# Start-up rework: splitting the key-ring clearing across engines, giving the q/k/v weights their own load semaphore, and reordering the initial constants

A Trainium2 kernel in raw Bass, reviewed for correctness before it was run.

## The reference

~~~python
import numpy as np
import jax
import jax.numpy as jnp
def _softmax(x, axis=-1):
    return jax.nn.softmax(x, axis=axis)
def _gelu(x):
    return jax.nn.gelu(x, approximate=True)
def _silu(x):
    return jax.nn.silu(x)
def _sigmoid(x):
    return jax.nn.sigmoid(x)
def _layernorm(x, axis=-1, eps=1e-05):
    m = jnp.mean(x, axis=axis, keepdims=True)
    v = jnp.var(x, axis=axis, keepdims=True)
    return (x - m) / jnp.sqrt(v + eps)
def _scatter_add(tgt, idx, src, axis=0):
    return tgt.at[idx].add(src)
def _segment_sum(src, seg, n):
    return jax.ops.segment_sum(src, seg, n)
kernel_name = 'mk_seq_preln_d1_jaxref_r8_dd3721'
def setup_inputs(seed: int=0):
    np.random.seed(seed)
    _w = jnp.asarray
    def _L0_attn_setup():
        import jax, jax.numpy as jnp
        import numpy as np
        B, L, D_IN, D_OUT, H, WIN = (1, 256, 128, 128, 16, 64)
        D_H = D_OUT // H
        key = jax.random.key(seed)
        ks = jax.random.split(key, 5)
        s = 0.02
        return {'x': jax.random.normal(ks[0], (B, L, D_IN), dtype=jnp.float32), 'Wq': jax.random.normal(ks[1], (D_IN, D_OUT), dtype=jnp.float32) * s, 'Wk': jax.random.normal(ks[2], (D_IN, D_OUT), dtype=jnp.float32) * s, 'Wv': jax.random.normal(ks[3], (D_IN, D_OUT), dtype=jnp.float32) * s, 'Wo': jax.random.normal(ks[4], (D_OUT, D_IN), dtype=jnp.float32) * s}
    _L0_attn_in = _L0_attn_setup()
    def _L0_ffn_setup():
        import jax, jax.numpy as jnp
        import numpy as np
        TOP_K = 2
        CAPACITY_FACTOR = 1.0
        key = jax.random.key(seed)
        ks = jax.random.split(key, 4)
        sl, bs, hs, ffn, E = (256, 8, 128, 512, 8)
        x = jax.random.normal(ks[0], (sl, bs, hs), dtype=jnp.float32)
        w_router = jax.random.normal(ks[1], (hs, E), dtype=jnp.float32) * 0.02
        w1 = jax.random.normal(ks[2], (E, hs, ffn), dtype=jnp.float32) * 0.02
        w2 = jax.random.normal(ks[3], (E, ffn, hs), dtype=jnp.float32) * 0.02
        bias = jnp.zeros((1, 1, hs), dtype=jnp.float32)
        return {'x': x, 'w_router': w_router, 'w1': w1, 'w2': w2, 'bias': bias}
    _L0_ffn_in = _L0_ffn_setup()
    _d = {'L0_attn_x': _L0_attn_in['x'], 'L0_attn_Wq': _L0_attn_in['Wq'], 'L0_attn_Wk': _L0_attn_in['Wk'], 'L0_attn_Wv': _L0_attn_in['Wv'], 'L0_attn_Wo': _L0_attn_in['Wo'], 'L0_ffn_w_router': _L0_ffn_in['w_router'], 'L0_ffn_w1': _L0_ffn_in['w1'], 'L0_ffn_w2': _L0_ffn_in['w2'], 'L0_ffn_bias': _L0_ffn_in['bias']}
    _x0 = _d['L0_attn_x']
    _d['L0_attn_x'] = jax.random.normal(jax.random.fold_in(jax.random.key(seed), 1), (8, 1024, 128), dtype=_x0.dtype)
    del _x0
    return _d
def reference(L0_attn_x, L0_attn_Wq, L0_attn_Wk, L0_attn_Wv, L0_attn_Wo, L0_ffn_w_router, L0_ffn_w1, L0_ffn_w2, L0_ffn_bias):
    def _L0_attn_ref(x, Wq, Wk, Wv, Wo):
        import jax, jax.numpy as jnp
        import numpy as np
        B, L, D_IN, D_OUT, H, WIN = (1, 256, 128, 128, 16, 64)
        D_H = D_OUT // H
        Bx, Lx, _ = x.shape
        W = min(WIN, Lx)
        scale = D_H ** (-0.5)
        def split_heads(t):
            return t.reshape(Bx, Lx, H, D_H).transpose(0, 2, 1, 3)
        q = split_heads(x @ Wq)
        k = split_heads(x @ Wk)
        v = split_heads(x @ Wv)
        offsets = jnp.arange(W) - (W - 1)
        idx = jnp.arange(Lx)[:, None] + offsets[None, :]
        invalid = idx < 0
        idx = jnp.clip(idx, 0, Lx - 1)
        k_win = jnp.take(k, idx, axis=2)
        v_win = jnp.take(v, idx, axis=2)
        scores = jnp.einsum('bhld,bhlwd->bhlw', q, k_win) * scale
        scores = jnp.where(invalid[None, None, :, :], -jnp.inf, scores)
        attn = jax.nn.softmax(scores, axis=-1)
        ctx = jnp.einsum('bhlw,bhlwd->bhld', attn, v_win)
        ctx = ctx.transpose(0, 2, 1, 3).reshape(Bx, Lx, D_OUT)
        return ctx @ Wo
    def _L0_ffn_ref(x, w_router, w1, w2, bias):
        import jax, jax.numpy as jnp
        import numpy as np
        TOP_K = 2
        CAPACITY_FACTOR = 1.0
        sl, bs, hs = x.shape
        E = w_router.shape[1]
        xf = x.reshape(-1, hs)
        T = xf.shape[0]
        capacity = int(CAPACITY_FACTOR * TOP_K * T / E)
        scores = jax.nn.softmax(xf @ w_router, axis=-1)
        expert_weights, top_experts = jax.lax.top_k(scores, TOP_K)
        flat_e = top_experts.reshape(-1)
        flat_w = expert_weights.reshape(-1)
        N = flat_e.shape[0]
        order = jnp.argsort(flat_e, stable=True)
        bin_ids = flat_e[order]
        tpe = jnp.zeros((E,), jnp.int32).at[flat_e].add(1)
        starts = jnp.cumsum(tpe) - tpe
        offsets = jnp.arange(N) - starts[bin_ids]
        valid = offsets < capacity
        slot = jnp.where(valid, bin_ids * capacity + offsets, E * capacity)
        src = order // TOP_K
        xb = jnp.zeros((E * capacity + 1, hs), x.dtype).at[slot].set(xf[src])
        xb = xb[:-1].reshape(E, capacity, hs)
        h = jax.nn.gelu(jnp.einsum('ech,ehf->ecf', xb, w1))
        y = jnp.einsum('ecf,efh->ech', h, w2).reshape(E * capacity, hs)
        yv = jnp.where(valid[:, None], y[jnp.minimum(slot, E * capacity - 1)], 0.0)
        out = jnp.zeros((T, hs), x.dtype).at[src].add(flat_w[order][:, None] * yv)
        return out.reshape(sl, bs, hs) + bias
    x = L0_attn_x
    x = x + _L0_attn_ref(_layernorm(x, axis=-1), L0_attn_Wq, L0_attn_Wk, L0_attn_Wv, L0_attn_Wo)
    x = x + _L0_ffn_ref(_layernorm(x, axis=-1), L0_ffn_w_router, L0_ffn_w1, L0_ffn_w2, L0_ffn_bias)
    return x
_drawn_inputs = setup_inputs
def setup_inputs(seed=0):
    import zlib
    import numpy as np
    out = dict(_drawn_inputs(seed))
    spreads = {'L0_ffn_bias': (0.0, 0.1)}
    factors = {'L0_attn_Wq': 8.0,
     'L0_attn_Wk': 8.0,
     'L0_attn_Wv': 8.0,
     'L0_attn_Wo': 7.971,
     'L0_ffn_w_router': 5.303,
     'L0_ffn_w1': 4.756,
     'L0_ffn_w2': 4.689}
    for name, (base, spread) in spreads.items():
        noise = np.random.default_rng([zlib.crc32(name.encode()), seed]).standard_normal(out[name].shape)
        drawn = base * np.exp(spread * noise) if base else spread * noise
        out[name] = jnp.asarray(drawn.astype(out[name].dtype))
    for name, factor in factors.items():
        out[name] = (out[name] * factor).astype(out[name].dtype)
    return out
~~~

## The kernel before

This version passed the check below.

Parts that the change does not touch are left out, as marked.

~~~python
import concourse.bass as bass
from concourse import mybir
from contextlib import ExitStack
F32 = mybir.dt.float32
F32R = mybir.dt.float32r
BF16 = mybir.dt.bfloat16
I32 = mybir.dt.int32
U32 = mybir.dt.uint32
ALU = mybir.AluOpType
ACT = mybir.ActivationFunctionType
AX = mybir.AxisListType
BATCH, SEQ, D = 8, 1024, 128
H, DH, WIN = 16, 8, 64
E, TOPK, F = 8, 2, 512
T = BATCH * SEQ
CAP = TOPK * T // E
P = 128
NTILE = T // P
NPAIR = NTILE // 2
PAIRS_PER_SEQ = SEQ // (2 * P)
GROUP = SEQ // P
NGROUP = NTILE // GROUP
BLK = WIN
UNITS = 8
HP = H // 2
QUADS = 4
HQ = H // QUADS
VW = 2 * DH + 2
ROW = D + E + 1
SPP = CAP // P
LEAD = 3
FRONT = 4
NEG = -1.0e30
EPS = 1e-5
MAGIC = float(0x5F3759DF)
LOWEST = -104.0
FC = F // P
ROUTED_AT = PAIRS_PER_SEQ - 2
START = 2
CHUNKS = SPP // 4
ADDED = 16 * 4 * CHUNKS // 2
def moe_block_kernel(nc, x, wq, wk, wv, wo, w_router, w1, w2, bias, out):
    ctx = ExitStack()
    with ctx:
        def sb(name, shape, dt=F32):
            return ctx.enter_context(nc.sbuf_tensor(name, shape, dt))
        def sem(name):
            return ctx.enter_context(nc.semaphore(name))
        slots_dram = nc.dram_tensor("slots_dram", (E * CAP, ROW), F32, kind="Internal").ap()
        rows_sb = sb("rows_sb", [P, FRONT + NTILE, ROW])
        logits_sb = sb("logits_sb", [P, FRONT + NTILE, E])
        wq_sb = sb("wq_sb", [P, D])
        wk_sb = sb("wk_sb", [P, D])
        wv_sb = sb("wv_sb", [P, D])
        wo_sb = sb("wo_sb", [HP * DH, 2, D])
        wr_sb = sb("wr_sb", [P, E])
        bias_sb = sb("bias_sb", [P, D])
        ident = sb("ident", [P, P])
        headmask = sb("headmask", [P, H])
        quadmask = sb("quadmask", [P, 2, HQ])
        window = sb("window", [BLK, 3, P])
        before = sb("before", [P, P], BF16)
        ones = sb("ones", [P, P], BF16)
        erank = sb("erank", [P, E])
        eslot = sb("eslot", [P, E])
# ... lines 66 to 76 left out
        qT = sb("qT", [P, 2, 2, 2 * P])
        kT = sb("kT", [P, QUADS, 4 * PAIRS_PER_SEQ + 1, P])
        v_sb = sb("v_sb", [P, 2, 4, HP, VW])
        qbd = [[sb(f"qbd{s}{half}", [P, 2, HQ, BLK]) for half in range(2)] for s in range(2)]
        negmax = sb("negmax", [P, 4, 4])
        probs = sb("probs", [P, 4, 4, P])
        probsT = sb("probsT", [P, 2, 4, P])
        rden = sb("rden", [P, 2, 2 * HP])
        ctx_sb = sb("ctx_sb", [P, 2, 3 * HP, DH])
        ctxT = sb("ctxT", [HP * DH, 2, 2, 2, BLK])
        xbias = sb("xbias", [P, 2, 2, D])
        r_m = sb("r_m", [P, GROUP])
# ... lines 89 to 91 left out
        r_oh = sb("r_oh", [P, 2, GROUP, E])
        r_sel = sb("r_sel", [P, GROUP + 1, E], BF16)
        r_pos = sb("r_pos", [P, GROUP, E])
        r_cnt = sb("r_cnt", [P, E])
        send_rows = sb("send_rows", [P, GROUP, ROW])
        slot_id = sb("slot_id", [P, 2, GROUP], I32)
        w1_sb = sb("w1_sb", [P, 2, F])
        w2_sb = sb("w2_sb", [P, 2, FC, D])
        with nc.sbuf_tensor("empty_rows", [P, SPP, ROW], F32) as empty_rows:
# ... lines 101 to 105 left out
        with nc.sbuf_tensor("x_sb", [P, FRONT + NTILE + 2 * 3, D], F32) as x_sb:
            pass
        hT = sb("hT", [P, 2, FC, 4 * P])
        bank = [ctx.enter_context(nc.psum_tensor(f"bank{i}", [P, 512], F32)) for i in range(8)]
        scores = bank[0:4]
        pt_ps = bank[4]
        o_ps = bank[5:7]
        misc = bank[7]
        last_rows = rows_sb[:, FRONT + NTILE - GROUP:, :]
        last_normed = rows_sb[:, FRONT + NTILE - 2:, 0:D]
        COUNTS = 256
        CTX_T, ATT = 0, 256
        def ctx_view(s):
            return o_ps[s][:, 0:2 * HP * VW].rearrange("p (j c) -> p j c", c=VW)
        ld_w = sem("ld_w")
        ld_x = [sem(f"ld_x{i}") for i in range(2)]
        c_pool = sem("c_pool")
        ld_mask = sem("ld_mask")
        c_dve = sem("c_dve")
        dve_chain = sem("dve_chain")
        d_init = sem("d_init")
        s_xn = sem("s_xn")
        s_xn2 = sem("s_xn2")
        s_xnT = sem("s_xnT")
        s_xnT_sb = sem("s_xnT_sb")
        s_qk = sem("s_qk")
        s_q_sb = sem("s_q_sb")
# ... lines 133 to 188 left out
        def keys_out(copy, m, quads):
            for g in quads:
                q = slice(32 * g, 32 * g + 32)
                blocks = misc[q, 2 * P:4 * P].rearrange("p (t b j) -> p t b j", t=2, b=2)
                for odd in range(2):
                    windows = kT[q, g, bass.ds(m % PAIRS_PER_SEQ * 4 + odd, 4), odd * BLK:odd * BLK + BLK]
                    last = copy(windows.rearrange("p (t w) j -> p t w j", t=2),
                                blocks[:, :, odd, :].unsqueeze(2).to_broadcast([32, 2, 2, BLK]))
            return last
        @block.sync
        def _(sp):
            xr = x.rearrange("b (s p) d -> p (b s) d", p=P)
            sp.dma_start(x_sb[:, FRONT:FRONT + 16, :], xr[:, 0:16, :]).then_inc(ld_x[0], 16)
            for src, dst in ((wq, wq_sb), (wk, wk_sb), (wv, wv_sb), (w_router, wr_sb)):
                sp.dma_start(dst[:, :], src).then_inc(ld_w, 16)
            wo4 = wo.rearrange("(j two d) n -> two j d n", two=2, d=DH)
            for two in range(2):
                for j in range(HP):
                    sp.dma_start(wo_sb[j * DH:(j + 1) * DH, two, :], wo4[two, j]).then_inc(ld_w, 16)
            sp.dma_start(bias_sb[:, :], bias.rearrange("a b d -> (a b) d").to_broadcast([P, D])).then_inc(ld_w, 16)
            sp.dma_start(x_sb[:, FRONT + 16:FRONT + NTILE, :], xr[:, 16:NTILE, :]).then_inc(ld_x[1], 16)
            sp.wait_ge(c_pool, 20)
            for e in range(E):
                sp.dma_start(slots_dram[e * CAP:(e + 1) * CAP, :].rearrange("(p j) w -> p (j w)", p=P),
                             empty_rows[:, :, :].rearrange("p j w -> p (j w)")).then_inc(d_init, 16)
            sp.dma_start(out[T:T + CAP, :].rearrange("(p j) w -> p j w", p=P),
                         empty_rows[:, :, 0:D]).then_inc(d_init, 16)
            out_tiles = out[0:T, :].rearrange("(t p) d -> p t d", p=P)
            def keep_rows(n):
                sp.wait_ge(s_xn2, n + 1)
                sp.dma_start(rows_sb[:, bass.ds(2 * n, 2), 0:D], xn2[:, :, :]).then_inc(s_rows, 16)
            def stage(g, n):
                sp.wait_ge(s_rows, START + 16 * (n + 1))
                sp.sem_inc(s_turn_sp, 1)
                sp.wait_ge(s_slot, g + 1)
                sp.dma_start(send_rows[:, :, :],
                             rows_sb[:, bass.ds(FRONT + g * GROUP, GROUP), :]).then_inc(s_send, 16)
            def put_out(n):
                sp.wait_ge(s_xbias, n + 1)
                sp.dma_start(out_tiles[:, bass.ds(2 * n, 2), :],
                             xbias[:, bass.ds(n % 2, 1)].rearrange("p o s d -> p (o s) d")).then_inc(s_out, 16)
            def pair(n, g=None):
# ... lines 231 to 234 left out
            keep_rows(0)
            walk(sp, pair)
            put_out(NPAIR - 1)
            keep_rows(NPAIR)
# ... lines 239 to 241 left out
            def load_weights(e, r):
                sp.dma_start(w1_sb[:, r:r + 1, :], w1_e[:, bass.ds(e, 1), :]).then_inc(ld_e[r], 16)
                sp.dma_start(w2_sb[:, r:r + 1, :, :], w2_e[:, bass.ds(e, 1)]).then_inc(ld_e[r], 16)
            def load_slots(e, r):
                for c in range(CHUNKS):
                    sp.dma_start(xg[:, r:r + 1, 4 * c:4 * c + 4, :].rearrange("p o j w -> p o (j w)"),
                                 slots_e[:, bass.ds(e, 1), 4 * c * ROW:4 * (c + 1) * ROW]).then_inc(ld_g[r][c], 16)
            load_weights(0, 0)
            load_weights(1, 1)
            sp.wait_ge(s_out, START + 16 * NPAIR)
            sp.wait_ge(d_init, 16 * (E + 1))
            sp.wait_ge(s_scat, 16 * TOPK * NTILE)
            load_slots(0, 0)
            load_slots(1, 1)
            with sp.Fori(1, E // 2) as ee:
                for r in range(2):
                    sp.wait_ge(f_y, CHUNKS * (2 * ee - 1 + r))
                    sp.sem_inc(s_turn_sp, 1)
                    load_weights(2 * ee + r, r)
                    for i in range(2):
                        sp.wait_ge(f_add[i], ADDED * (2 * ee - 1 + r))
                        sp.sem_inc(s_turn_sp, 1)
                    load_slots(2 * ee + r, r)
        @block.gpsimd
        def _(pool):
            pool.memset(ident[:, :], 0.0).then_inc(c_pool, 1)
            pool.memset(headmask[:, :], 1.0).then_inc(c_pool, 1)
            pool.memset(window[:, :, :], 0.0).then_inc(c_pool, 1)
            pool.memset(before[:, :], 1.0).then_inc(c_pool, 1)
            pool.wait_ge(c_pool, 4)
            pool.affine_select(out=ident[:, :], in_=ident[:, :], compare_op=ALU.not_equal, fill=1.0, base=0,
                               pattern=[[-1, P]], channel_multiplier=1).then_inc(c_pool, 1)
            pool.affine_select(out=headmask[:, :], in_=headmask[:, :], compare_op=ALU.is_ge, fill=0.0, base=0,
                               pattern=[[-DH, H]], channel_multiplier=1).then_inc(c_pool, 1)
            pool.affine_select(out=before[:, :], in_=before[:, :], compare_op=ALU.is_gt, fill=0.0, base=0,
                               pattern=[[1, P]], channel_multiplier=-1).then_inc(c_pool, 1)
            pool.wait_ge(c_pool, 7)
            pool.affine_select(out=headmask[:, :], in_=headmask[:, :], compare_op=ALU.is_ge, fill=0.0,
                               base=DH - 1, pattern=[[DH, H]], channel_multiplier=-1).then_inc(c_pool, 1)
            for w, blk in enumerate((0, 1, 0)):
                own, other = slice(blk * BLK, blk * BLK + BLK), slice((1 - blk) * BLK, (1 - blk) * BLK + BLK)
                pool.affine_select(out=window[:, w, own], in_=window[:, w, own], compare_op=ALU.is_ge,
                                   fill=NEG, base=0, pattern=[[-1, BLK]], channel_multiplier=1).then_inc(c_pool, 1)
                pool.affine_select(out=window[:, w, other], in_=window[:, w, other], compare_op=ALU.is_gt,
                                   fill=NEG, base=0, pattern=[[1, BLK]], channel_multiplier=-1).then_inc(c_pool, 1)
            pool.wait_ge(c_pool, 14)
            pool.memset(window[:, 2, BLK:], NEG).then_inc(c_pool, 1)
            def late_constants():
                pool.memset(empty_rows[:, :, :], 0.0).then_inc(c_pool, 1)
                pool.iota(rows_sb[:, FRONT:FRONT + NTILE, ROW - 1].bitcast(I32), pattern=[[P, NTILE]], base=0,
                          channel_multiplier=1).then_inc(c_pool, 1)
                pool.iota(erank[:, :], pattern=[[-1, E]], base=E, channel_multiplier=0,
                          allow_small_or_imprecise_dtypes=True).then_inc(c_pool, 1)
                pool.iota(eslot[:, :], pattern=[[CAP, E]], base=0, channel_multiplier=0,
                          allow_small_or_imprecise_dtypes=True).then_inc(c_pool, 1)
                pool.wait_ge(c_pool, 19)
                pool.iota(empty_rows[:, :, ROW - 1].bitcast(I32), pattern=[[1, SPP]], base=T,
                          channel_multiplier=SPP).then_inc(c_pool, 1)
            def spread_queries(m, s):
                for half in range(2):
                    q = qT[:, half, bass.ds(m % 2, 1), s * P:(s + 1) * P].rearrange("p o (b q) -> p (o b) q", b=2)
                    heads = quadmask[:, half, :].unsqueeze(1).unsqueeze(3)
                    last = pool.tensor_tensor(out=qbd[s][half][:, :, :, :],
                                              in0=q.unsqueeze(2).to_broadcast([P, 2, HQ, BLK]),
                                              in1=heads.to_broadcast([P, 2, HQ, BLK]), op=ALU.mult)
                last.then_inc(s_qbd, 1)
            def send(rows, tiles):
                for j in tiles:
# ... lines 310 to 320 left out
                    pool.wait_ge(s_send, 16 * g + 16)
                    pool.sem_inc(s_turn_pool, 1)
                    send(send_rows, range(GROUP // 2))
                pool.wait_ge(s_scores, UNITS * n + 8)
                spread_queries(n + 1, 1)
            def leave(n):
                pool.wait_ge(s_x2, START + 2 * n + 2)
                pool.wait_ge(s_out, START + 16 * n)
                pool.tensor_tensor(out=xbias[:, bass.ds(n % 2, 1)].rearrange("p o s d -> p (o s) d"),
                                   in0=x_sb[:, bass.ds(2 * n + FRONT, 2), :],
                                   in1=bias_sb[:, :].unsqueeze(1).to_broadcast([P, 2, D]),
                                   op=ALU.add).then_inc(s_xbias, 1)
            pool.wait_ge(c_dve, 2)
            pool.wait_ge(s_q_sb, 1)
            spread_queries(0, 0)
            spread_queries(0, 1)
            late_constants()
            pool.wait_ge(ld_w, 16 * 21)
            pair(0)
            with pool.Fori(1, PAIRS_PER_SEQ) as n:
                pair(n)
                leave(n - 1)
            pool.wait_ge(d_init, 16 * (E + 1))
            with pool.Fori(1, BATCH) as b:
                for i in range(PAIRS_PER_SEQ):
                    n = b * PAIRS_PER_SEQ + i
                    pair(n, b - 1 if i == ROUTED_AT + 1 else None)
                    leave(n - 1)
                send(send_rows, range(GROUP // 2, GROUP))
                pool.wait_ge(s_scat, 16 * TOPK * GROUP * b)
# ... lines 351 to 367 left out
                            compute_op=ALU.add).then_inc(f_add[c % 2], 16)
                pool.wait_ge(f_add[0], ADDED * (2 * ee + r + 1))
                pool.sem_inc(s_turn_pool, 1)
                pool.wait_ge(f_add[1], ADDED * (2 * ee + r + 1))
                pool.sem_inc(f_added, 1)
            pool.wait_ge(s_out, START + 16 * NPAIR)
            with pool.Fori(0, E // 2) as ee:
                for r in range(2):
                    add_results(ee, r)
        @block.scalar
        def _(act):
            act.wait_ge(c_pool, 15)
            act.wait_ge(c_dve, 1)
            for g in range(QUADS):
                other = slice(BLK, P) if g < QUADS // 2 else slice(0, BLK)
                of_pairs = kT[other, g, 0:4 * PAIRS_PER_SEQ, :].rearrange("p (i b) j -> p i b j", b=2)
                for blk in range(2):
                    act.dma_start(of_pairs[:, 1 - blk:, blk, :],
                                  window[:, blk:blk + 1, :].to_broadcast([BLK, 2 * PAIRS_PER_SEQ - (1 - blk), P])
                                  ).then_inc(ld_mask, 16)
                act.dma_start(kT[other, g, 0, :], window[:, 2, :]).then_inc(ld_mask, 16)
            def query_key(m):
                act.wait_ge(s_qk, m + 1)
                for half in range(2):
                    f = slice(half * P // 2, (half + 1) * P // 2)
                    last = nc.scalar.activation(qT[f, half, bass.ds(m % 2, 1), :].rearrange("p o q -> p (o q)"),
                                                misc[f, 0:2 * P], ACT.Copy, scale=float(DH) ** -0.5)
                last.then_inc(s_q_sb, 1)
                keys_out(nc.scalar.copy, m, range(QUADS // 2)).then_inc(s_k01_sb, 1)
            def values(m):
                act.wait_ge(s_v, m + 1)
                low, high = slice(0, BLK), slice(BLK, P)
                def put(half, ring, windows, t):
                    v = v_sb[half, bass.ds(ring, 1), windows, :, 0:2 * DH].rearrange("p o w j c -> p (o w) j c")
                    tile = misc[half, t * P:(t + 1) * P].rearrange("p (j c) -> p j c", j=HP).unsqueeze(1)
                    return nc.scalar.activation(v, tile.to_broadcast([BLK, windows.stop - windows.start, HP, 2 * DH]),
                                                ACT.Copy)
                put(low, m % 2, slice(0, 2), 0)
# ... lines 406 to 409 left out
            def exps(n, k):
                act.wait_ge(s_max, UNITS * n + k + 1)
                for c in range(4):
                    last = nc.scalar.activation(probs[:, k % 4, c, :], scores[k % 4][:, c * P:(c + 1) * P], ACT.Exp,
                                                bias=negmax[:, k % 4, c:c + 1])
                last.then_inc(s_exp, 1)
            def context_T(n, s):
                act.wait_ge(s_ctxT, 2 * n + s + 1)
                nc.scalar.activation(ctxT[:, s, :, :, :],
                                     o_ps[s][0:HP * DH, CTX_T:CTX_T + 2 * P].rearrange(
                                         "p (b h q) -> p h b q", b=2, h=2), ACT.Copy).then_inc(s_ctxT_sb, 1)
            def router_T(n):
                act.wait_ge(s_xn2T, START + n + 1)
                nc.scalar.activation(xn2T[:, :], misc[:, 0:2 * P], ACT.Copy).then_inc(s_xn2T_sb, 1)
            def gate_exps(g):
                act.wait_ge(s_shift, g + 1)
                nc.scalar.activation(r_ex[:, :, :], r_sh[:, :, :], ACT.Exp).then_inc(s_rexp, 1)
            def pair(n, g=None, first=False):
# ... lines 428 to 432 left out
                    if k == 1 and not first:
                        context_T(n - 1, 1)
                    if k == 1:
                        query_key(n + 1)
                    if k == 3:
                        values(n + 1)
                    if k == 3 and g is not None:
                        gate_exps(g)
                    if k == 5:
                        router_T(n)
                    if k == 6:
                        context_T(n, 0)
            act.wait_ge(c_dve, 2)
            query_key(0)
            values(0)
            for k in range(LEAD):
                exps(0, k)
            pair(0, first=True)
            walk(act, pair)
            context_T(NPAIR - 1, 1)
            router_T(NPAIR)
            router_T(NPAIR + 1)
            gate_exps(NGROUP - 1)
            def slots_hi(q, c):
                act.wait_ge(f_xT, q + 1)
                nc.scalar.activation(xT_hl[:, c % 2, 0, :], pt_ps[:, :], ACT.Copy).then_inc(f_xT_hi, 1)
            def experts(ee, last=False):
                for c in range(2 * CHUNKS):
                    q = ee * 2 * CHUNKS + c
                    for f in range(FC):
                        act.wait_ge(f_h, q * FC + f + 1)
                        nc.scalar.activation(hT[:, c % 2, f, :], bank[f][:, :], ACT.Gelu_apprx_tanh).then_inc(f_gelu, 1)
                    if not (last and c == 2 * CHUNKS - 1):
                        slots_hi(q + 1, c + 1)
            slots_hi(0, 0)
            with act.Fori(0, E // 2 - 1) as ee:
                experts(ee)
            experts(E // 2 - 1, last=True)
        @block.vector
        def _(dve):
# ... lines 473 to 480 left out
            def norms(chain, first, second, steps, normed=xn2):
                tiles = [x_sb[:, bass.ds(2 * a + FRONT + s, 1), :].rearrange("p o d -> p (o d)")
                         for a in (first, second) if a is not None for s in range(2)]
                w = len(tiles)
                v, y, a = veps[:, 0:w], rs_y[:, 0:w], rs_a[:, 0:w]
                mean, diff = meanvar[:, 0:w, 0], meanvar[:, 0:w, 1]
                for step in steps:
# ... lines 488 to 518 left out
                    else:
                        i = 0
                        for which, dst, done in ((first, xn, s_xn), (second, normed, s_xn2)):
                            if which is None:
                                continue
                            for s in range(2):
                                last = nc.vector.tensor_scalar(dst[:, s, :], tiles[i], meanvar[:, i, 0:1],
                                                               rs_y[:, i:i + 1], ALU.subtract, ALU.mult)
                                i += 1
                            last.then_inc(done, 1)
            ALL = range(16)
            def prep_T(m):
                dve.wait_ge(s_xnT, m + 1)
                nc.vector.tensor_copy(xnT[:, :], misc[:, 0:2 * P]).then_inc(s_xnT_sb, 1)
            def keys(m):
                dve.wait_ge(s_q_sb, m + 1)
                keys_out(nc.vector.tensor_copy, m, range(QUADS // 2, QUADS)).then_inc(s_k23_sb, 1)
            def score_max(n, k):
                dve.wait_ge(s_scores, UNITS * n + k + 1)
# ... lines 538 to 583 left out
            def shift(chain, g, part):
                lg = logits_sb[:, bass.ds(FRONT + g * GROUP, GROUP), :]
                if part == 0:
                    chain.mark(nc.vector.tensor_reduce(r_m[:, :], lg, AX.X, ALU.max))
# ... lines 588 to 596 left out
            def gates(chain, g, part):
                if part == 0:
                    chain.wait()
                    nc.vector.tensor_tensor(out=r_sel[:, 0:GROUP, :], in0=r_oh[:, 0, :, :], in1=r_oh[:, 1, :, :],
                                            op=ALU.add).then_inc(s_sel, 1)
                    dve.wait_ge(s_rexp, g + 1)
# ... lines 603 to 606 left out
                else:
                    chain.wait()
                    nc.vector.tensor_tensor(out=rows_sb[:, bass.ds(FRONT + g * GROUP, GROUP), D:D + E], in0=r_ex[:, :, :],
                                            in1=r_m[:, :].unsqueeze(2).to_broadcast([P, GROUP, E]), op=ALU.mult)
            def positions(chain, g, part):
                if part == 0:
                    dve.wait_ge(s_pos, g + 1)
                    pos = misc[:, COUNTS:COUNTS + (GROUP + 1) * E].rearrange("p (t e) -> p t e", e=E)
                    chain.mark(nc.vector.tensor_tensor(out=r_pos[:, :, :], in0=pos[:, 0:GROUP, :],
                                                       in1=r_cnt[:, :].unsqueeze(1).to_broadcast([P, GROUP, E]),
                                                       op=ALU.add))
                    chain.wait()
                    chain.mark(nc.vector.tensor_tensor(out=r_cnt[:, :], in0=pos[:, GROUP, :], in1=r_cnt[:, :],
                                                       op=ALU.add))
                    return
# ... lines 622 to 647 left out
                elif at == 2:
                    for part in ("others", "largest", "equal"):
                        pick(chain, 1, part)
                elif at == 3:
                    for part in ("ranks", "first", "mark"):
                        pick(chain, 1, part)
                elif at == 4:
                    for part in range(3):
                        gates(chain, g, part)
                elif at == 7:
                    for part in range(6):
                        positions(chain, g, part)
            nc.vector.memset(x_sb[:, 0:FRONT, :], 0.0)
            nc.vector.memset(x_sb[:, FRONT + NTILE:, :], 0.0)
            nc.vector.memset(kT[:, :, :, :], 0.0)
            nc.vector.memset(ones[:, :], 1.0)
            nc.vector.memset(ctx_sb[:, :, 2 * HP:, :], 0.0)
            nc.vector.memset(v_sb[:, :, :, :, 2 * DH:], 1.0)
            nc.vector.memset(v_sb[BLK:, 0, 0, :, 0:2 * DH], 0.0)
            nc.vector.memset(r_sel[:, GROUP, :], 0.0)
            nc.vector.memset(r_cnt[:, :], 0.0).then_inc(c_dve, 1)
            for i, free in enumerate((s_x2, s_xn2T, s_lg_sb, s_pt_sb, s_rows, s_out, s_sent, f_added)):
                nc.vector.memset(scratch[:, i:i + 1], 0.0).then_inc(free, START)
            nc.vector.memset(scratch[:, 15:16], 0.0).then_inc(f_y_sb, 2)
            dve.wait_ge(c_dve, 1)
            chain = Chain(0)
            dve.wait_ge(ld_x[0], 16)
            norms(chain, 0, None, ALL)
            dve.wait_ge(c_pool, 8)
            for half in range(2):
                f, other = (slice(h * BLK, (h + 1) * BLK) for h in (half, 1 - half))
                nc.vector.tensor_reduce(quadmask[f, half, :], headmask[f, :].rearrange("p (g h) -> p h g", g=QUADS),
                                        AX.X, ALU.add)
                nc.vector.memset(quadmask[other, half, :], 1.0)
                one_hot = ident[other, other].unsqueeze(1).to_broadcast([BLK, 8, BLK])
                last = nc.vector.tensor_copy(qT[other, half, :, :].rearrange("p r (b q) -> p (r b) q", q=BLK), one_hot)
            last.then_inc(c_dve, 1)
            prep_T(0)
            keys(0)
            dve.wait_ge(s_xnT, 1)
            norms(chain, 1, None, ALL)
            for k in range(LEAD):
                score_max(0, k)
            norms(chain, 2, -2, range(8))
            PRE = chain.steps
            PRE -= 1
            PER, ROUTE_STEPS = 15 + 2, 2 + 10 + 2 + 6
            def norm_step(chain, n, slot):
                if slot >= 8:
                    norms(chain, n + 3, n - 1, (slot - 8,))
                else:
                    norms(chain, n + 2, n - 2, (slot + 8,))
            def pair(n, g=None, first=False):
                chain = Chain(n * PER + PRE + ROUTE_STEPS * pair.routed + (1 if first else 0))
                for k in range(UNITS):
                    probs_T(n, k)
                    if k == 1:
                        prep_T(n + 1)
                    if k == 4:
                        dve.wait_ge(s_x2, START + 2 * n)
# ... lines 708 to 723 left out
                    if k == 5:
                        normalise(chain, n, 0)
                    if g is not None:
                        route(chain, g, k)
                    if k == 7:
                        logits(n)
                        residual(n, 0)
                assert chain.steps == (PER if not first else PER - 1) + (0 if g is None else ROUTE_STEPS)
            pair.routed = 0
            pair(0, first=True)
            pair(1)
            dve.wait_ge(ld_x[1], 16)
            dve.wait_ge(c_pool, 20)
            with dve.Fori(2, PAIRS_PER_SEQ) as n:
                pair(n)
            with dve.Fori(1, BATCH) as b:
                pair.routed = b - 1
                with dve.Fori(0, ROUTED_AT) as i:
                    pair(b * PAIRS_PER_SEQ + i)
                pair(b * PAIRS_PER_SEQ + ROUTED_AT, b - 1)
                pair.routed = b
                pair(b * PAIRS_PER_SEQ + ROUTED_AT + 1)
            chain = Chain(NPAIR * PER + PRE + ROUTE_STEPS * (BATCH - 1))
            normalise(chain, NPAIR - 1, 1)
            dve.wait_ge(s_xn2T, START + NPAIR)
# ... lines 749 to 804 left out
        def _(pe):
            mm = nc.tensor.matmul
            def prep_T(m):
                pe.wait_ge(s_xn, m + 1)
                for s in range(2):
                    last = nc.tensor.transpose(misc[:, s * P:(s + 1) * P], xn[:, s, :], ident[:, :])
                last.then_inc(s_xnT, 1)
            def query_key(m):
                pe.wait_ge(s_xnT_sb, m + 1)
                mm(misc[:, 0:2 * P], wq_sb[:, :], xnT[:, :], start=True, stop=True)
                mm(misc[:, 2 * P:4 * P], wk_sb[:, :], xnT[:, :], start=True, stop=True).then_inc(s_qk, 1)
            def values(m):
                pe.wait_ge(s_k01_sb, m + 1)
                pe.wait_ge(s_k23_sb, m + 1)
                for t in range(2):
                    last = mm(misc[:, t * P:(t + 1) * P], xnT[:, t * P:(t + 1) * P], wv_sb[:, :], start=True, stop=True)
                last.then_inc(s_v, 1)
            def score(m, k):
                s, blk, half = k // 4, (k // 2) % 2, k % 2
                if k % 4 == 0:
                    pe.wait_ge(s_qbd, 2 * m + s + 1)
# ... lines 826 to 828 left out
                for c in range(4):
                    j = 4 * half + c
                    h = 2 * j % HQ
                    keys = kT[:, 2 * j // HQ, bass.ds(m % PAIRS_PER_SEQ * 4 + 2 * s + blk, 1), :]
                    last = mm(scores[k % 4][:, c * P:(c + 1) * P],
                              qbd[s][half][:, blk, h:h + 2, :].rearrange("p h q -> p (h q)"),
                              keys.rearrange("p o j -> p (o j)"), start=True, stop=True)
                last.then_inc(s_scores, 1)
# ... lines 837 to 842 left out
            def weighted(n, k):
                s, blk, half = k // 4, (k // 2) % 2, k % 2
                pe.wait_ge(s_pt_sb, START + UNITS * n + k + 1)
                if k == 0:
# ... lines 847 to 849 left out
                for c in range(4):
                    j = 4 * half + c
                    v = v_sb[:, bass.ds(n % 2, 1), 2 * s + blk, j, 0:2 * DH + 1].rearrange("p o c -> p (o c)")
                    last = mm(ctx_view(s)[:, blk * HP + j, 0:2 * DH + 1], probsT[:, k % 2, c, :], v, start=True, stop=True)
                last.then_inc(s_pv, 1)
            def context_T(n, s):
                pe.wait_ge(s_ctx, 2 * n + s + 1)
                for blk in range(2):
                    last = nc.tensor.transpose(o_ps[s][:, CTX_T + blk * P:CTX_T + (blk + 1) * P],
                                               ctx_sb[:, s, blk * HP:(blk + 2) * HP, :].rearrange("p j d -> p (j d)"),
                                               ident[:, :])
                last.then_inc(s_ctxT, 1)
# ... lines 862 to 866 left out
                last.then_inc(s_att, 1)
            def router_T(n, normed=xn2):
                pe.wait_ge(s_xn2, n + 1)
                for s in range(2):
                    last = nc.tensor.transpose(misc[:, s * P:(s + 1) * P], normed[:, s, :], ident[:, :])
                last.then_inc(s_xn2T, 1)
            def router(n):
                for s in range(2):
                    last = mm(misc[:, s * E:(s + 1) * E], xn2T[:, s * P:(s + 1) * P], wr_sb[:, :], start=True, stop=True)
                last.then_inc(s_lg, 1)
            pe.wait_ge(c_pool, 5)
            prep_T(0)
            pe.wait_ge(ld_w, 16 * 21)
            query_key(0)
            values(0)
            pe.wait_ge(c_dve, 2)
            pe.wait_ge(ld_mask, 16 * 3 * QUADS)
            for k in range(LEAD):
                score(0, k)
            pe.wait_ge(s_v_sb, 1)
            def counts(g):
                pe.wait_ge(s_sel, g + 1)
                sel = r_sel[:, :, :].rearrange("p t e -> p (t e)")
                W = (GROUP + 1) * E
                mm(misc[:, COUNTS:COUNTS + W], before[:, :], sel, start=True, stop=False)
                for back in range(1, GROUP + 1):
                    last = mm(misc[:, COUNTS + back * E:COUNTS + W], ones[:, :], sel[:, 0:W - back * E], start=False, stop=(back == GROUP))
                last.then_inc(s_pos, 1)
            def pair(n, g=None, first=False):
                for k in range(UNITS):
# ... lines 897 to 905 left out
                    if k == 0:
                        pe.wait_ge(s_lg_sb, START + n)
                        prep_T(n + 1)
                    if k == 1:
                        if not first:
# ... lines 911 to 916 left out
                    if k == 5:
                        pe.wait_ge(s_v_sb, n + 2)
                        router_T(n)
                    if k == 6:
                        context_T(n, 0)
                        pe.wait_ge(s_xn2T_sb, n + 1)
                        if g is not None:
                            counts(g)
                        router(n)
                    if k == 7:
                        project(n, 0)
            pair(0, first=True)
            pe.wait_ge(c_pool, 20)
            walk(pe, pair)
            weighted(NPAIR - 1, UNITS - 1)
            context_T(NPAIR - 1, 1)
            project(NPAIR - 1, 1)
            pe.wait_ge(s_lg_sb, START + NPAIR)
            router_T(NPAIR)
            pe.wait_ge(s_xn2T_sb, NPAIR + 1)
            router(NPAIR)
            pe.wait_ge(s_lg_sb, START + NPAIR + 1)
            router_T(NPAIR + 1, last_normed)
            pe.wait_ge(s_xn2T_sb, NPAIR + 2)
            router(NPAIR + 1)
            pe.wait_ge(s_lg_sb, START + NPAIR + 2)
            counts(NGROUP - 1)
            PARTS = ((0, 0), (0, 1), (1, 0))
# ... lines 945 to 992 left out
_INS = ["L0_attn_x", "L0_attn_Wq", "L0_attn_Wk", "L0_attn_Wv", "L0_attn_Wo", "L0_ffn_w_router",
        "L0_ffn_w1", "L0_ffn_w2", "L0_ffn_bias"]
def kernel(**inputs):
# ... lines 996 to 1001 left out
    for name in _INS:
        a = _np.ascontiguousarray(inputs[name])
        arrays[f"in_{name}"] = a
        args.append(nc.dram_tensor(f"in_{name}", a.shape, _mybir.dt.from_np(a.dtype), kind="ExternalInput").ap())
    out = nc.dram_tensor("out_0", (T + CAP, D), _mybir.dt.float32, kind="ExternalOutput").ap()
# ... lines 1007 to 1010 left out
~~~

## The change

The change shortens the path from launch to the first attention scores. The Q, K and V weights get their own semaphore, so the first projections no longer wait for the router, output and bias loads. The clearing of `kT` is cut down and split between GpSimd (quads 0 and 1) and VectorE (the idle rows of quads 2 and 3, and window 0 of their key rows). The VectorE memsets of `x_sb`, `ones`, `ctx_sb`, `v_sb`, `r_sel` and `r_cnt` move behind the first normalisation and the first transpose copy, and the `c_dve` and `c_pool` thresholds are renumbered to match.

~~~diff
--- before.py
+++ after.py
@@ -116,8 +116,9 @@
         COUNTS = 256
         CTX_T, ATT = 0, 256
         def ctx_view(s):
             return o_ps[s][:, 0:2 * HP * VW].rearrange("p (j c) -> p j c", c=VW)
+        ld_qkv = sem("ld_qkv")
         ld_w = sem("ld_w")
         ld_x = [sem(f"ld_x{i}") for i in range(2)]
         c_pool = sem("c_pool")
         ld_mask = sem("ld_mask")
@@ -198,17 +199,18 @@
         @block.sync
         def _(sp):
             xr = x.rearrange("b (s p) d -> p (b s) d", p=P)
             sp.dma_start(x_sb[:, FRONT:FRONT + 16, :], xr[:, 0:16, :]).then_inc(ld_x[0], 16)
-            for src, dst in ((wq, wq_sb), (wk, wk_sb), (wv, wv_sb), (w_router, wr_sb)):
-                sp.dma_start(dst[:, :], src).then_inc(ld_w, 16)
+            for src, dst in ((wq, wq_sb), (wk, wk_sb), (wv, wv_sb)):
+                sp.dma_start(dst[:, :], src).then_inc(ld_qkv, 16)
+            sp.dma_start(wr_sb[:, :], w_router).then_inc(ld_w, 16)
             wo4 = wo.rearrange("(j two d) n -> two j d n", two=2, d=DH)
             for two in range(2):
                 for j in range(HP):
                     sp.dma_start(wo_sb[j * DH:(j + 1) * DH, two, :], wo4[two, j]).then_inc(ld_w, 16)
             sp.dma_start(bias_sb[:, :], bias.rearrange("a b d -> (a b) d").to_broadcast([P, D])).then_inc(ld_w, 16)
             sp.dma_start(x_sb[:, FRONT + 16:FRONT + NTILE, :], xr[:, 16:NTILE, :]).then_inc(ld_x[1], 16)
-            sp.wait_ge(c_pool, 20)
+            sp.wait_ge(c_pool, 21)
             for e in range(E):
                 sp.dma_start(slots_dram[e * CAP:(e + 1) * CAP, :].rearrange("(p j) w -> p (j w)", p=P),
                              empty_rows[:, :, :].rearrange("p j w -> p (j w)")).then_inc(d_init, 16)
             sp.dma_start(out[T:T + CAP, :].rearrange("(p j) w -> p j w", p=P),
@@ -285,17 +287,18 @@
                 pool.affine_select(out=window[:, w, other], in_=window[:, w, other], compare_op=ALU.is_gt,
                                    fill=NEG, base=0, pattern=[[1, BLK]], channel_multiplier=-1).then_inc(c_pool, 1)
             pool.wait_ge(c_pool, 14)
             pool.memset(window[:, 2, BLK:], NEG).then_inc(c_pool, 1)
+            pool.memset(kT[:, 0:2, :, :], 0.0).then_inc(c_pool, 1)
             def late_constants():
                 pool.memset(empty_rows[:, :, :], 0.0).then_inc(c_pool, 1)
                 pool.iota(rows_sb[:, FRONT:FRONT + NTILE, ROW - 1].bitcast(I32), pattern=[[P, NTILE]], base=0,
                           channel_multiplier=1).then_inc(c_pool, 1)
                 pool.iota(erank[:, :], pattern=[[-1, E]], base=E, channel_multiplier=0,
                           allow_small_or_imprecise_dtypes=True).then_inc(c_pool, 1)
                 pool.iota(eslot[:, :], pattern=[[CAP, E]], base=0, channel_multiplier=0,
                           allow_small_or_imprecise_dtypes=True).then_inc(c_pool, 1)
-                pool.wait_ge(c_pool, 19)
+                pool.wait_ge(c_pool, 20)
                 pool.iota(empty_rows[:, :, ROW - 1].bitcast(I32), pattern=[[1, SPP]], base=T,
                           channel_multiplier=SPP).then_inc(c_pool, 1)
             def spread_queries(m, s):
                 for half in range(2):
@@ -329,14 +332,14 @@
                 pool.tensor_tensor(out=xbias[:, bass.ds(n % 2, 1)].rearrange("p o s d -> p (o s) d"),
                                    in0=x_sb[:, bass.ds(2 * n + FRONT, 2), :],
                                    in1=bias_sb[:, :].unsqueeze(1).to_broadcast([P, 2, D]),
                                    op=ALU.add).then_inc(s_xbias, 1)
-            pool.wait_ge(c_dve, 2)
+            pool.wait_ge(c_dve, 1)
             pool.wait_ge(s_q_sb, 1)
             spread_queries(0, 0)
             spread_queries(0, 1)
             late_constants()
-            pool.wait_ge(ld_w, 16 * 21)
+            pool.wait_ge(ld_w, 16 * 18)
             pair(0)
             with pool.Fori(1, PAIRS_PER_SEQ) as n:
                 pair(n)
                 leave(n - 1)
@@ -376,10 +379,11 @@
                     add_results(ee, r)
         @block.scalar
         def _(act):
             act.wait_ge(c_pool, 15)
-            act.wait_ge(c_dve, 1)
-            for g in range(QUADS):
+            for g in (2, 3, 0, 1):
+                if g == 0:
+                    act.wait_ge(c_pool, 16)
                 other = slice(BLK, P) if g < QUADS // 2 else slice(0, BLK)
                 of_pairs = kT[other, g, 0:4 * PAIRS_PER_SEQ, :].rearrange("p (i b) j -> p i b j", b=2)
                 for blk in range(2):
                     act.dma_start(of_pairs[:, 1 - blk:, blk, :],
@@ -441,9 +445,8 @@
                     if k == 5:
                         router_T(n)
                     if k == 6:
                         context_T(n, 0)
-            act.wait_ge(c_dve, 2)
             query_key(0)
             values(0)
             for k in range(LEAD):
                 exps(0, k)
@@ -656,21 +659,15 @@
                         gates(chain, g, part)
                 elif at == 7:
                     for part in range(6):
                         positions(chain, g, part)
-            nc.vector.memset(x_sb[:, 0:FRONT, :], 0.0)
-            nc.vector.memset(x_sb[:, FRONT + NTILE:, :], 0.0)
-            nc.vector.memset(kT[:, :, :, :], 0.0)
-            nc.vector.memset(ones[:, :], 1.0)
-            nc.vector.memset(ctx_sb[:, :, 2 * HP:, :], 0.0)
-            nc.vector.memset(v_sb[:, :, :, :, 2 * DH:], 1.0)
-            nc.vector.memset(v_sb[BLK:, 0, 0, :, 0:2 * DH], 0.0)
-            nc.vector.memset(r_sel[:, GROUP, :], 0.0)
-            nc.vector.memset(r_cnt[:, :], 0.0).then_inc(c_dve, 1)
+            nc.vector.memset(kT[96:128, 2, :, :], 0.0)
+            nc.vector.memset(kT[64:96, 3, :, :], 0.0)
+            nc.vector.memset(kT[64:96, 2, 0, :], 0.0)
+            nc.vector.memset(kT[96:128, 3, 0, :], 0.0)
             for i, free in enumerate((s_x2, s_xn2T, s_lg_sb, s_pt_sb, s_rows, s_out, s_sent, f_added)):
                 nc.vector.memset(scratch[:, i:i + 1], 0.0).then_inc(free, START)
             nc.vector.memset(scratch[:, 15:16], 0.0).then_inc(f_y_sb, 2)
-            dve.wait_ge(c_dve, 1)
             chain = Chain(0)
             dve.wait_ge(ld_x[0], 16)
             norms(chain, 0, None, ALL)
             dve.wait_ge(c_pool, 8)
@@ -680,10 +677,20 @@
                                         AX.X, ALU.add)
                 nc.vector.memset(quadmask[other, half, :], 1.0)
                 one_hot = ident[other, other].unsqueeze(1).to_broadcast([BLK, 8, BLK])
                 last = nc.vector.tensor_copy(qT[other, half, :, :].rearrange("p r (b q) -> p (r b) q", q=BLK), one_hot)
+                if half == 0:
+                    prep_T(0)
             last.then_inc(c_dve, 1)
-            prep_T(0)
+            nc.vector.memset(x_sb[:, 0:FRONT, :], 0.0)
+            nc.vector.memset(x_sb[:, FRONT + NTILE:, :], 0.0)
+            nc.vector.memset(ones[:, :], 1.0)
+            nc.vector.memset(ctx_sb[:, :, 2 * HP:, :], 0.0)
+            nc.vector.memset(v_sb[:, :, :, :, 2 * DH:], 1.0)
+            nc.vector.memset(v_sb[BLK:, 0, 0, :, 0:2 * DH], 0.0)
+            nc.vector.memset(r_sel[:, GROUP, :], 0.0)
+            nc.vector.memset(r_cnt[:, :], 0.0).then_inc(c_dve, 1)
+            dve.wait_ge(c_dve, 2)
             keys(0)
             dve.wait_ge(s_xnT, 1)
             norms(chain, 1, None, ALL)
             for k in range(LEAD):
@@ -732,9 +739,9 @@
             pair.routed = 0
             pair(0, first=True)
             pair(1)
             dve.wait_ge(ld_x[1], 16)
-            dve.wait_ge(c_pool, 20)
+            dve.wait_ge(c_pool, 21)
             with dve.Fori(2, PAIRS_PER_SEQ) as n:
                 pair(n)
             with dve.Fori(1, BATCH) as b:
                 pair.routed = b - 1
@@ -875,13 +882,14 @@
                     last = mm(misc[:, s * E:(s + 1) * E], xn2T[:, s * P:(s + 1) * P], wr_sb[:, :], start=True, stop=True)
                 last.then_inc(s_lg, 1)
             pe.wait_ge(c_pool, 5)
             prep_T(0)
-            pe.wait_ge(ld_w, 16 * 21)
+            pe.wait_ge(ld_qkv, 16 * 3)
             query_key(0)
             values(0)
             pe.wait_ge(c_dve, 2)
             pe.wait_ge(ld_mask, 16 * 3 * QUADS)
+            pe.wait_ge(ld_w, 16 * 18)
             for k in range(LEAD):
                 score(0, k)
             pe.wait_ge(s_v_sb, 1)
             def counts(g):
@@ -925,9 +933,9 @@
                         router(n)
                     if k == 7:
                         project(n, 0)
             pair(0, first=True)
-            pe.wait_ge(c_pool, 20)
+            pe.wait_ge(c_pool, 21)
             walk(pe, pair)
             weighted(NPAIR - 1, UNITS - 1)
             context_T(NPAIR - 1, 1)
             project(NPAIR - 1, 1)
~~~

## The check

The check is the build for the chip, then a run in the instruction-level simulator with its race detector on. The run must end, and the outputs must be finite and agree with the reference within bounds. The ways it can end:

A. it passes
B. a data race: two accesses to the same memory (SBUF, PSUM or DRAM) that nothing orders, a PSUM bank conflict among them
C. a semaphore race: a wait that different increments can meet, or an increment or clear that is not ordered with a wait and can change what the wait sees
D. deadlock or hang: instructions wait on each other for ever, whether the build finds the cycle, the simulator stops, or the run times out
E. NaN or inf turns up in an output or on the way
F. wrong values: finite, but they differ from the reference by more than the check allows
G. a read of memory that was never written or still holds another tile's data, or an access out of bounds
H. the build refuses the kernel: no space, an operand or instruction that the hardware rules do not allow, or a check of the builder such as low-precision accumulation
I. the chip stops the program with an error

## The review, before the run

**Coverage of `kT`, now that it is no longer cleared whole.** This is the riskiest part. It has 17 windows per quad, and `score` reads index `m % 4 * 4 + 2 * s + blk`, at most 15, over all 128 partitions.
- Quads 0 and 1 are cleared completely by `pool.memset(kT[:, 0:2, :, :], 0.0)`.
- In quads 2 and 3, partitions 0–63 receive masks. `blk=1` covers windows 1,3,…,15, `blk=0` covers 2,…,14, and a third DMA covers window 0.
- The idle 32 partitions are `kT[96:128, 2]` and `kT[64:96, 3]`, and both are cleared.
- The key partitions are filled by `keys_out`. Even blocks go to windows 4m'..4m'+3, columns 0–63. Odd blocks go to 4m'+1..4m'+4, columns 64–127.
- Of the windows that `score` reads, only window 0, columns 64–127, is never filled with keys. The two `[..., 0, :]` memsets cover it.
- Window 4 takes its odd half from pair 0, before pair 1 reads it. Mask rows of window 16 stay unwritten and are never read.

**Order on `kT`.**
- ACT passes `act.wait_ge(c_pool, 16)` before the DMAs into quads 0 and 1, and therefore before its own `keys_out` on them. Increment 15 is the `window` memset and 16 is the `kT` memset, in Pool order.
- The earlier DMAs for quads 2 and 3 touch partitions 0–63. The VectorE memsets touch 64–127, so nothing overlaps.
- VectorE's `keys(0)` follows `dve.wait_ge(c_dve, 2)`, which covers its memsets.
- PE waits for `c_dve` 2 and for `ld_mask` 192 = 16·3·4.

**`c_dve` renumbered.** Value 1 now means quadmask and the one-hot part of `qT`; 2 means the memsets.
- Pool needs only 1 plus `s_q_sb` for `spread_queries`. The half-0 copy precedes the half-1 copy that carries the increment.
- PE and VectorE wait for 2.

**ACT no longer waits on `c_dve`.** This deserves the least trust.
- `query_key(0)` can run beside the half-1 one-hot copy. ACT writes `qT[0:64, 0]` and `qT[64:128, 1]`; VectorE writes `qT[64:128, 0]` and `qT[0:64, 1]`. These are disjoint.
- `values(0)` writes `v_sb` columns 0–15, while VectorE sets columns 16–17 and zeroes window 0 of ring 0 in the high half.
- Those memsets precede `keys(0)`. PE `values` waits `s_k23_sb`, and ACT waits `s_v`. The order is transitive, so interleaved strides cannot be flagged, and the later overwrite of the zeroed window is ordered too.

**Counts.**
- `c_pool`: 4+3+1+6+1 = 15, then `kT` 16, then four constants reach 20 (`pool.wait_ge(c_pool, 20)`), then 21. SP, VectorE and PE all wait 21. The waits for 5 and 8 keep their meaning.
- `ld_qkv`: three DMAs, 48. `ld_w`: router 1 + `wo` 16 + bias 1 = 18. Both waits match.
- PE waits `ld_w` before any `router` or `project`; Pool waits it before `leave` uses `bias_sb`.
- `chain.steps` is unchanged, since no `norms` call is added or dropped.

**Moved memsets.**
- The front of `x_sb` is first read by `norms(chain, 2, -2, ...)`, after the `c_dve` 2 wait. `norms` for pairs 0 and 1 touch only loaded rows.
- `ones`, `ctx_sb`, `r_sel` and `r_cnt` are used only after that point.
- The START increments happen earlier, but they do not stand for the moved data.

**Deadlock.** VectorE `prep_T(0)` needs PE's transposes, which need `s_xn` and `c_pool` 5. PE `query_key(0)` needs `xnT` and `ld_qkv`. ACT needs `c_pool` 16, which Pool reaches without waiting on VectorE. Pool then needs `c_dve` 1 and `s_q_sb`. SP issues every `ld_qkv` and `ld_w` load before it waits for `c_pool` 21. There is no cycle.

**PSUM and build.** `misc` is handed over as before; moving `prep_T(0)` earlier keeps its `s_xnT` and `s_xnT_sb` handshake. The new memsets start at partitions 64 or 96 and span 32, and Pool's is plain SBUF. One more semaphore is harmless. Values are unchanged.

Chances: A 0.89, B 0.04, C 0.01, D 0.02, E 0.01, F 0.01, G 0.01, H 0.01, I 0.00.

Forecast: A.

## The result

The version passed the check.

## An earlier try

An earlier version of this change read memory that it had not written, or went out of bounds:

~~~text
RuntimeError: Attempt to read data for sbuf tensor kT (id: 34) accessed memory that's partially uninitialized
~~~

From that version to this one:

~~~diff
--- before.py
+++ after.py
@@ -656,18 +656,20 @@
                         pick(chain, 1, part)
                 elif at == 4:
                     for part in range(3):
                         gates(chain, g, part)
                 elif at == 7:
                     for part in range(6):
                         positions(chain, g, part)
             nc.vector.memset(kT[96:128, 2, :, :], 0.0)
             nc.vector.memset(kT[64:96, 3, :, :], 0.0)
+            nc.vector.memset(kT[64:96, 2, 0, :], 0.0)
+            nc.vector.memset(kT[96:128, 3, 0, :], 0.0)
             for i, free in enumerate((s_x2, s_xn2T, s_lg_sb, s_pt_sb, s_rows, s_out, s_sent, f_added)):
                 nc.vector.memset(scratch[:, i:i + 1], 0.0).then_inc(free, START)
             nc.vector.memset(scratch[:, 15:16], 0.0).then_inc(f_y_sb, 2)
             chain = Chain(0)
             dve.wait_ge(ld_x[0], 16)
             norms(chain, 0, None, ALL)
             dve.wait_ge(c_pool, 8)
             for half in range(2):
                 f, other = (slice(h * BLK, (h + 1) * BLK) for h in (half, 1 - half))
~~~

## Which parts matter

Each of these was run through the same check:

- the change without its part at lines 445 to 668 (from `act.wait_ge(c_dve, 2)`) of the kernel before: failed with a data race ("RaceCondition: Single-core race (core 0) / WRITE(kT) without proper synchronization with prior op WRITE(kT) which is DVE instruction #3, but this WRITE is only synchronized with DVE instructions through #0. / Prior Instruction I-1837 : DVE Memset out=[dt.float32@kT_set:[[8704, 128], [1, 8704]]] mode=Const constant=0 ")
- the change without its part at lines 672 to 736 (from `dve.wait_ge(c_dve, 1)`) of the kernel before: deadlocked ("DeadlockException: Deadlock detected! / simulate(): machine quiescent with 21 timeline(s) still parked — deadlock: /   core 0 I-1848: parked on SemWait { wait: SyncWait { sync_type: semaphore, id: 106, ant_name: Some("c_dve"), wait_mode: sem_ge_imm, wait_value: Some(1), wait_reg: None }, receive_overhead_ns: 11 }")

## Why

The version holds because `kT` is split into regions with one early writer each, and every later reader or overwriter waits for that writer.

**What must be cleared in `kT`.** `score` reads windows `m % PAIRS_PER_SEQ * 4 + 2 * s + blk`, so 0 to 15, over all 128 partitions.
- Quads 0 and 1 are cleared whole by `pool.memset(kT[:, 0:2, :, :], 0.0)`.
- In quads 2 and 3, partitions 0–63 get masks for windows 0 to 15. The idle rows get `kT[96:128, 2, :, :]` and `kT[64:96, 3, :, :]`.
- The key rows are filled by `keys_out`. The even block goes to windows 4i to 4i+3, columns 0–63. The odd block goes to 4i+1 to 4i+4, columns 64–127.
- Window 0, columns 64–127 of the key rows, is therefore never filled by keys. `kT[64:96, 2, 0, :]` and `kT[96:128, 3, 0, :]` cover it.

The earlier try lacked exactly those two lines and failed with "accessed memory that's partially uninitialized" on `kT`. Window 16 is also partly unwritten, but no index of `score` reaches it.

**Who writes `kT` early, and why VectorE's memsets need no order with the others.** VectorE's four memsets touch partitions 64–127 of quads 2 and 3. ACT's first mask DMAs touch partitions 0–63 of those quads. Pool's memset touches only quads 0 and 1, and ACT waits for it with `act.wait_ge(c_pool, 16)` before it sends masks there.

The run without lines 445 to 668 put back the full VectorE clear, 8704 = 4·17·128 elements per partition. It raced with another write of `kT` that was "only synchronized with DVE instructions through #0". `act.wait_ge(c_dve, 1)` was already gone in that variant. The restored `act.wait_ge(c_dve, 2)` stands after the mask DMAs in ACT's code and could not order them. The message does not name the second writer; Pool's memset and ACT's DMAs both fit.

**Later writes and reads of `kT`.** On VectorE, `dve.wait_ge(c_dve, 2)` stands between the memsets and `keys(0)`, which overwrites columns 0–63 of window 0. PE waits for `c_dve` 2 and for `ld_mask` at 16·3·4 = 192 before it scores.

**`c_dve` renumbered.** Value 1 now comes from the half-1 one-hot copy and value 2 from the `r_cnt` memset. The old `dve.wait_ge(c_dve, 1)` had to leave with them. With lines 672 to 736 left out, that wait stands ahead of `last.then_inc(c_dve, 1)` in VectorE's own code, and the earlier `r_cnt` increment is gone. VectorE would be both waiter and only source, with the wait first. The run deadlocked on `c_dve` at 1. The message names no engine, and Pool also waits for that value.

**ACT without its `c_dve` waits.** `query_key(0)` writes `qT[0:64, 0]` and `qT[64:128, 1]`; the one-hot copies write the opposite halves. `values(0)` follows `s_v`, PE's `values` waits for `s_k23_sb`, and `keys(0)` follows `c_dve` 2. The `v_sb` memsets are therefore done first.

**Counts.**
- `ld_qkv` gets 3 DMAs, 48.
- `ld_w` gets 1 + 16 + 1 = 18 DMAs, 288. A wait left at 16·21 = 336 could never be met (not run).
- `c_pool` reaches 15, 16 with `kT`, 20 with four constants, then 21. A wait left at 20 in SP could release the `empty_rows` DMAs before the last iota (not run).

**Not settled.** No run isolates the `ld_qkv` split, the `c_pool` renumbering or the quad order `(2, 3, 0, 1)`. No timing is shown, so the gain is open.

## On a chip

The pass says nothing about time: the Trainium skill's SBUF page says VectorE in a two-port mode and GpSimd block each other, and for trn2 it lists copy, cast and `tensor_scalar` for those modes, not memset, so how well Pool's clear overlaps VectorE's other work on a chip is open. The VectorE page says program order alone does not make a same-engine read-after-write safe; in the code, `dve.wait_ge(c_dve, 2)` stands between the moved memsets and their first VectorE readers. No chip run is shown.

## The review in hindsight

The forecast was right, and the step that decided it was the cell-by-cell coverage of `kT`: "Only window 0, columns 64–127, is never filled with keys. The two `[..., 0, :]` memsets cover it." The earlier try failed on an uninitialised read of `kT` with just those two lines missing.

The second deciding step was "The earlier DMAs for quads 2 and 3 touch partitions 0–63. The VectorE memsets touch 64–127, so nothing overlaps." The run with the full VectorE clear put back raced on `kT`, which shows that VectorE's clear must now keep off what the other early writers touch; the message does not say whether the mask DMAs or Pool's memset was the other writer.

There are two small flaws. The review calls the `kT` coverage "the riskiest part" and then gives "the least trust" to ACT's removed waits. The failed try points at the first. Its deadlock paragraph walks between engines but does not say outright that VectorE's own old wait for `c_dve` 1 had to go, which follows from the code and fits the second run with a part left out.

## What to carry to other kernels

When a whole-buffer clear is narrowed to what other writers do not fill, list every cell the reader touches, edge windows included, and name its writer; a ring's first window can lack the half that an earlier neighbour would have filled. When a wait on the old clear is dropped, check that what remains of the clear is disjoint from what the engine that waited writes and reads, or is ordered with it in some other way, because an overlap that nothing orders is a race. When increments of a semaphore move later in an engine's code, look for that engine's own waits that now stand ahead of them.
